# A change to a kernel

A Trainium2 kernel in raw Bass. Each change is traced through the code before it is run; then its result is given, and at the end why.

## The inputs

The reference program's inputs, by name, type and shape:

~~~text
x: float32 [8, 192, 48, 48]
L0_conv_in_proj_w: float32 [768, 192]
L0_conv_conv_w: float32 [384, 1, 3, 3]
L0_conv_conv_b: float32 [384]
L0_conv_x_proj_w: float32 [4, 44, 384]
L0_conv_dt_w: float32 [4, 384, 12]
L0_conv_dt_b: float32 [4, 384]
L0_conv_A_logs: float32 [1536, 16]
L0_conv_Ds: float32 [1536]
L0_conv_ln_w: float32 [384]
L0_conv_ln_b: float32 [384]
L0_conv_out_proj_w: float32 [192, 384]
L1_conv_w_qkv: float32 [576, 192]
L1_conv_b_qkv: float32 [576]
L1_conv_w_dw: float32 [576, 1, 3, 3]
L1_conv_b_dw: float32 [576]
L1_conv_w_proj: float32 [192, 192]
L1_conv_b_proj: float32 [192]
L1_conv_temperature: float32 [4, 1, 1]
~~~

## The kernel

This version passes the check below. Parts that the changes do not touch are left out, as marked.

~~~python
from contextlib import ExitStack
import numpy as np
import concourse.bass as bass
from concourse import mybir
F32 = mybir.dt.float32
BF16 = mybir.dt.bfloat16
ALU = mybir.AluOpType
ACT = mybir.ActivationFunctionType
ds = bass.ds
NB, C, H, W = 8, 192, 48, 48
L = H * W
CP = 96
CT = C // CP
DI = 384
J = DI // 128
K, N, R = 4, 16, 12
CH = 8 * W
NC = L // CH
HP = H + 2
PAD = HP * HP
JC = J * CH
HEADS, HD = 4, 48
PAIRS = HEADS // 2
MT = L // 128
QC = 2 * CH
QT = 6
GN_OPS = 21
LN65536 = 16.0 * float(np.log(2.0))
U = 0
DTS = U + 2 * J * L
DT0 = (64, 0, 96, 32)
ROWS = 4
ROWB = DTS + L
ROWC = ROWB + 2 * ROWS * CH
Y = ROWC + 2 * ROWS * CH
XS = Y + J * L
NH = 4
DEL, DU, DBU, HB = (XS + i * JC for i in (0, 2, 4, 8))
SCAN_END = HB + NH * JC
# ... lines 40 to 57 stand in the diff
Z = J * L
SQ = 0
XN0 = Y + J * L
PADS = PAD + 4
V = 0
XP2 = V + PAIRS * L
XN1 = XP2 + 3 * PADS
AREA = SCAN_END + 2 * JC
X = AREA - CT * L
VT = X - MT * PAIRS * 128
KZ = VT - PAIRS * L
Q = KZ - PAIRS * L
PB = Q - 4 * QC
XPAD = J * L
XF = XPAD + PADS + 8
WCUR = XF + CT * L
KS = XN1 + CT * L
SUMS = KS + 10 * MT
assert SUMS + 128 <= PB
assert XN0 + CT * L <= X and XN1 + CT * L <= Q and WCUR + CT * 128 <= PB and STG + 2 * L <= XS
assert XF >= XPAD + L and XPAD == XP2 + L
def build(nc, t, out):
    ctx = ExitStack()
    with ctx:
        def sb(name, shape, dt=F32):
            return ctx.enter_context(nc.sbuf_tensor(name, shape, dt))
        def sem(name):
            return ctx.enter_context(nc.semaphore(name))
        w_in = sb("w_in", [CP, CT, 2 * DI])
        w_xp = sb("w_xp", [128, J, 2, 128])
        w_dt = sb("w_dt", [128, K, DI])
        ident = sb("ident", [128, 128])
        a_neg = sb("a_neg", [128, J, K, N])
        d_skip = sb("d_skip", [128, J, K])
        d_sum = sb("d_sum", [128, J, 2])
        d_diag = sb("d_diag", [128, J, 128])
        w_cv = sb("w_cv", [128, J, 9])
        b_cv = sb("b_cv", [128, J])
        b_dt = sb("b_dt", [128, J, K])
        ln_w = sb("ln_w", [128, J])
        ln_b = sb("ln_b", [128, J])
        w_out = sb("w_out", [128, J, C])
        gmat = sb("gmat", [CP, CP])
        mean_m = sb("mean_m", [128, 128])
        w_qkv = sb("w_qkv", [CP, CT, QT * 128])
        b_qkv = sb("b_qkv", [128, QT])
        w_dw = sb("w_dw", [128, QT, 9])
# ... lines 105 to 172 left out
        stored = sem("stored")
# ... lines 174 to 185 left out
        xp_dv = sem("xp_dv")
# ... lines 187 to 191 left out
        scan = sem("scan")
        dbus = sem("dbus")
        carry = sem("carry")
        hcs = sem("hcs")
# ... lines 196 to 202 left out
        yev = sem("yev")
        dp_mm = sem("dp_mm")
        dp_rd = sem("dp_rd")
        dp_a = sem("dp_a")
        dp_v = sem("dp_v")
# ... lines 208 to 211 left out
        cen = sem("cen")
# ... lines 213 to 216 left out
        nrm = sem("nrm")
        gate = sem("gate")
        o_mm = sem("o_mm")
        x1s = sem("x1s")
# ... lines 221 to 241 left out
        x2s = sem("x2s")
# ... lines 243 to 258 left out
        def wait_stored(e, b):
            e.wait_ge(stored, b * 16 + 16)
# ... lines 261 to 264 left out
        def snap(e, v):
            return v if isinstance(v, int) else e.snap(v)
        def conv_taps(e, base, i, done, src, dst, w, bias):
            base = snap(e, base + 18 * i)
# ... lines 269 to 284 left out
        def copy_vt(e, b, p, g):
            n = (min(4 * g + 4, MT) - 4 * g) * 128
            e.wait_ge(vt_mm, b * 10 + (5 * p + g + 1))
            e.activation(vt[:, p, 4 * g:min(4 * g + 4, MT)],
                         ps[:, 3 + g % 2, 0:n].rearrange("p (m c) -> p m c", c=128), ACT.Copy).then_inc(vt_ev, 1)
# ... lines 290 to 293 left out
        def walk(e, body):
            for k in range(K):
                last, nxt = ((k - 1, NC - 1) if k else None), ((k + 1, 0) if k < K - 1 else None)
                body(k, 0, 0, last, (k, 1))
                with e.Fori(0, 2) as cc:
                    c = e.snap(2 * cc)
                    body(k, c + 1, 1, (k, c), (k, c + 2))
                    body(k, c + 2, 0, (k, c + 1), (k, c + 3))
                body(k, NC - 1, 1, (k, NC - 2), nxt)
        def pos(k, c):
            return c * CH if k < 2 else (NC - 1) * CH - c * CH
# ... lines 305 to 313 left out
        def y_chunk(k, c):
            if k % 2 == 0:
                return y_v[:, :, ds(pos(k, c), CH)]
            return y_v.rearrange("p j (h w) -> p j w h", h=H)[:, :, ds(c * 8 if k < 2 else (NC - 1) * 8 - c * 8, 8), :]
        def y_psum(k):
            p = ps[:, 5:8, 0:CH]
            return p if k % 2 == 0 else p.rearrange("p j (w h) -> p j w h", w=8)
        @block.sync
        def _(e):
# ... lines 323 to 333 left out
            def c_group(g, k, c, q):
                before = ROWS * ((q + 2) % 4) + ROWS
                e.wait_ge(hcp, g * NP + (NP * (q // 2) + sum(n < before for n in POOL_N)))
                alone(e)
                e.wait_ge(c_ps, g * ND + (ND * (q // 2) + sum(n < before for n in DVE_N)))
                row_group(g, k, c, q, N, row_c, c_in)
            def scan_rows(b):
                for o in range(2):
                    e.wait_ge(xp_dv, b * 12 + (6 * o + 8))
# ... lines 343 to 348 left out
                b_group(e.snap(b * 24), 0, 0, 0)
                def body(k, c, par, last, nxt):
                    g = e.snap(b * 24 + (c + k * NC))
                    for q in range(4):
                        if q < 3:
                            b_group(g, k, c, q + 1)
                        elif nxt:
                            if nxt[0] != k and nxt[0] == 1:
                                e.wait_ge(rows_out[1], b * 16 + 16)
                                alone(e)
                            b_group(g + 1, *nxt, 0)
                        c_group(g, k, c, q)
                walk(e, body)
            def image(b, nxt):
# ... lines 363 to 366 left out
                e.dma_start(xf, t["x"][ds(nxt, 1)].rearrange("o (t p) l -> p (o t) l", p=CP)).then_inc(x_in, 16)
                e.wait_ge(x2s, b * 12 + 16)
                e.dma_start(out[ds(b, 1)].rearrange("o (t p) l -> p (o t) l", p=CP), x_v).then_inc(stored, 16)
# ... lines 370 to 373 left out
            e.wait_ge(stored, (NB + 1) * 16)
        @block.tensor
        def _(e):
# ... lines 377 to 394 left out
                if j:
                    e.wait_ge(in_ev, 3 * j)
                in_proj_tile(j)
            def front(b):
                for o in range(2):
                    e.wait_ge(gel if o == 0 else uwh, b * 3 + 3)
                    alone(e)
                    with e.Fori(0, 3) as cc:
                        for s in range(2):
                            e.wait_ge(xp_ev, b * 12 + cc * 2 + (6 * o + s + 1))
                            e.wait_ge(xp_dv, b * 12 + cc * 2 + (6 * o + s + 1))
                            for j in range(J):
                                m = e.matmul(ps[:, 2 * o + s, 0:CH], w_xp[:, j, o],
                                             u_v[:, o, j, ds(cc * 2 * CH + s * CH, CH)], start=j == 0, stop=j == J - 1)
                            m.then_inc(xp_mm, 1)
            def scan_phase(b):
                def delta_tile(k, c, j, bank=0):
                    e.matmul(ps[:, bank, 0:CH], w_dt[:, k, j * 128:(j + 1) * 128], dts[:, ds(pos(k, c), CH)],
                             start=True, stop=True).then_inc(dp_mm, 1)
                for j in range(J):
                    delta_tile(0, 0, j, 2 + j)
                for q in range(GM):
                    n, bank = ct_group(q)
                    for i in range(n):
                        o, t = divmod(8 * q + i, MT)
                        m = e.matmul(ps[:, bank, 64 * i:64 * i + 64], stage[:, o, t * 128:(t + 1) * 128],
                                     ident[0:4 * N, 0:4 * N], is_transpose=True)
                    m.then_inc(ct_mm, 1)
                e.wait_ge(ct_cp, b * GM + GM)
                def turn(g, m):
                    n, at, tt = turn_at(m)
                    if tt == 0:
                        e.wait_ge(scan, g * 48 + (3 + 3 * n + 3))
                    e.wait_ge(turn_cp, g * NT + (NT + at))
                    for j in range(J):
                        i = e.matmul(ps[:, 0, j * 128:(j + 1) * 128], hb[:, n % NH, j, tt * 128:(tt + 1) * 128],
                                     ident[:], is_transpose=True)
                    i.then_inc(turn_mm, 1)
                def turned_sum(g, m):
                    n, at, tt = turn_at(m)
                    e.wait_ge(turn_cp, g * NT + (NT + at + 1))
                    for j in range(J):
                        i = e.matmul(ps[:, 5 + j, tt * 128:(tt + 1) * 128], ht[:, tt, j * 128:(j + 1) * 128], ident[:],
                                     start=False, stop=False)
                    i.then_inc(turn_sum, 1)
                def state_sum(g, i):
                    if i in POOL_N:
# ... lines 442 to 450 stand in the diff
                    for i in SUM_ORDER:
                        if SUM_AT[i] == m and i in POOL_N:
                            state_sum(g, i)
                    if turn_at(m):
                        turn(g, m)
                    if turn_at(m - 1):
                        turned_sum(g, m - 1)
                    for i in SUM_ORDER:
                        if SUM_AT[i] == m and i in DVE_N:
# ... lines 460 to 480 stand in the diff
                                e.matmul(ps[:, 5 + j, 0:CH], d_diag[:, j], u_v[:, 0, j, ds(pos(k, c), CH)],
                                         start=False, stop=False)
                            else:
                                e.matmul(y_psum(k)[:, j], ident[:], y_chunk(k, c)[:, j], start=False, stop=False)
                walk(e, body)
                g = e.snap(b * 24 + 23)
                slot(g, N)
                slot(g, N + 1)
            def back(b):
                alone(e)
                with e.Fori(0, 3) as cc:
                    for s in range(2):
                        e.wait_ge(cen, b * 6 + cc * 2 + (s + 1))
                        for j in range(J):
                            m = e.matmul(ps[:, 6 + s, 0:CH], mean_m[:], y_v[:, j, ds(cc * 2 * CH + s * CH, CH)],
                                         start=j == 0, stop=j == J - 1)
                        m.then_inc(mu_mm, 1)
                with e.Fori(0, 3) as cc:
                    for s in range(2):
                        e.wait_ge(sqs, b * 6 + cc * 2 + (s + 1))
                        e.wait_ge(nrm, b * 18 + cc * 6 + (3 * s + 3))
                        for j in range(J):
                            m = e.matmul(ps[:, s, 0:CH], mean_m[:], sq_v[:, j, ds(cc * 2 * CH + s * CH, CH)],
                                         start=j == 0, stop=j == J - 1)
                        m.then_inc(var_mm, 1)
                e.wait_ge(xnz, b * 2 + 2)
                e.wait_ge(cen, b * 6 + 8)
                alone(e)
                with e.Fori(0, 3) as cc:
                    for s in range(2):
                        for j in range(J):
                            e.wait_ge(z_ge, b * 18 + cc * 6 + (3 * s + j + 1))
                            for k in range(CT):
                                m = e.matmul(ps[:, 2 + 3 * s + j, 0:CH], w_in[:, k, DI + j * 128:DI + (j + 1) * 128],
                                             xn0[:, k, ds(cc * 2 * CH + s * CH, CH)], start=k == 0, stop=k == CT - 1)
                            m.then_inc(z_mm, 1)
                e.wait_ge(z_ge, b * 18 + 24)
                alone(e)
                with e.Fori(0, 3) as cc:
                    for s in range(2):
                        e.wait_ge(gate, b * 18 + cc * 6 + (3 * s + 3))
                        for h in range(CT):
                            e.wait_ge(x1s, b * 12 + cc * 4 + (2 * s + h + 1))
                            for j in range(J):
                                m = e.matmul(ps[0:CP, 2 * s + h, 0:CH], w_out[:, j, h * CP:(h + 1) * CP],
                                             y_v[:, j, ds(cc * 2 * CH + s * CH, CH)], start=j == 0, stop=j == J - 1)
                            m.then_inc(o_mm, 1)
            def attention(b):
# ... lines 529 to 565 left out
                for p in range(PAIRS):
                    if p == 0:
# ... lines 568 to 573 left out
                        for c in range(NC):
# ... lines 575 to 579 left out
                    else:
                        e.wait_ge(ex, (b * 6 + 3) * 36 + 3)
                        group_sum(b + 1, 0, 0)
                        for c in range(NC):
# ... lines 584 to 604 left out
                    for c in range(3):
                        turn = e.snap(b * 6 + (c + 3 * p))
                        base = e.snap(turn * 36)
# ... lines 608 to 625 left out
                                             pb[:, w % 4, s * CH:(s + 1) * CH], start=m == 0, stop=m == MT - 1)
                            i.then_inc(pv, 1)
                        if p == 1:
                            e.wait_ge(ex, base + 3)
                            in_proj_tile(b * 3 + c + 3)
                        scores(0)
                        for m in range(MT):
                            if m + 1 < MT:
                                scores(m + 1)
                            values(2 * m)
                            values(2 * m + 1)
                e.wait_ge(o_ev, b * 6 + 7)
                row_sum(1, 0)
                row_sum(1, 1)
                for c in range(NC):
                    if c + 2 < NC:
                        row_sum(1, c + 2)
                    e.wait_ge(on, b * 12 + (6 + c + 1))
                    for h in range(CT):
                        e.wait_ge(x2s, b * 12 + (2 * c + h + 1))
                        for p in range(PAIRS):
                            m = e.matmul(ps[0:CP, 4 + 2 * (c % 2) + h, 0:CH], w_pr[:, p, h * CP:(h + 1) * CP],
                                         q_v[:, p, c * CH:(c + 1) * CH], start=p == 0, stop=p == PAIRS - 1)
                        m.then_inc(p_mm, 1)
            with e.Fori(0, NB) as b:
                for i, f in enumerate((front, scan_phase, back, attention)):
                    if i == 1:
                        wait_stored(e, b)
                        alone(e)
                    f(b)
                    barrier(e, b, i)
        @block.vector
        def _(e):
            e.memset(ones[:], 1.0).then_inc(prepared, 1)
            e.memset(eps5[:], 1e-5).then_inc(prepared, 1)
            e.memset(ntiny[:], -1e-24).then_inc(prepared, 1)
            e.memset(stiny[:], 65536e-24).then_inc(prepared, 1)
            e.memset(ln_shift[:], 0.5 * LN65536).then_inc(prepared, 1)
            e.wait_ge(consts, 16 * len(loads))
            e.memset(zeros[:], 0.0).then_inc(prepared, 1)
            e.scalar_tensor_tensor(out=t_neg[:], in0=t_all[:], scalar=-1.0, in1=t_all[:],
                                   op0=ALU.mult, op1=ALU.min).then_inc(prepared, 1)
            e.tensor_tensor(d_sum[:], d_skip[:, :, 0:2], d_skip[:, :, 2:4], ALU.add).then_inc(prepared, 1)
            e.wait_ge(prepared, 8)
            e.tensor_tensor(d_sum[:, :, 0], d_sum[:, :, 0], d_sum[:, :, 1], ALU.add).then_inc(prepared, 1)
            e.wait_ge(prepared, 9)
            for j in range(J):
                e.tensor_scalar(d_diag[:, j], ident[:], d_sum[:, j, 0:1], None, ALU.mult).then_inc(prepared, 1)
            e.wait_ge(exp_a, 1)
            e.tensor_scalar(a_neg[:], a_neg[:], -1.0, None, ALU.mult).then_inc(prepared, 1)
            for s, v in ((xp_dv, 2), (scan, 3), (hcs, 1), (yev, 1), (cen, 2), (x1s, 4), (x2s, 4), (nrm, 6), (stored, 16),
                         (turn_mm, NT), (turn_cp, NT), (turn_sum, NT)):
                e.sem_inc(s, v)
            e.wait_ge(prepared, 13)
            def channel_stats(x):
                for k in range(CT):
                    for i in range(6):
                        e.bn_stats(gst[:, k, i], x[:, k, i * CH:(i + 1) * CH]).then_inc(gn_v, 1)
            def groupnorm(b, q, x, xn):
                g = snap(e, (b * 2 + q) * GN_OPS)
                e.wait_ge(gn_v, g + 12)
                alone(e)
                for k in range(CT):
                    e.bn_aggr(gmv[:, k], gst[:, k].rearrange("p a c -> p (a c)")).then_inc(gn_v, 1)
                e.wait_ge(gn_v, g + 14)
                e.wait_ge(gn_p, b * 4 + (2 * q + 1))
                e.tensor_tensor(gdm[:], gmv[:, :, 0], ps[0:CP, 5, 0:CT], ALU.subtract).then_inc(gn_v, 1)
                e.tensor_copy(gmean[:], ps[0:CP, 5, 0:CT]).then_inc(gn_v, 1)
                e.wait_ge(gn_v, g + 16)
                e.tensor_tensor(gd2[:], gdm[:], gdm[:], ALU.mult).then_inc(gn_v, 1)
                e.wait_ge(gn_v, g + 17)
                e.tensor_tensor(gq[:], gd2[:], gmv[:, :, 1], ALU.add).then_inc(gn_v, 1)
                e.wait_ge(gn_a, b * 4 + (2 * q + 2))
                e.scalar_tensor_tensor(out=gnb[:, q], in0=gmean[:], scalar=-1.0, in1=grs[:, q],
                                       op0=ALU.mult, op1=ALU.mult).then_inc(gn_v, 1)
                e.wait_ge(gn_v, g + 19)
                for k in range(CT):
                    e.tensor_scalar(xn[:, k], x[:, k], grs[:, q, k:k + 1], gnb[:, q, k:k + 1],
                                    ALU.mult, ALU.add).then_inc(gn_v, 1)
            def conv_tiles(b):
                e.wait_ge(pad0, b + 1)
                for j in range(J):
                    e.wait_ge(in_ev, b * 9 + (3 * j + 3))
                    conv_taps(e, b * 54, j, conv, xpad, u_v[:, 0, j], w_cv, b_cv)
            e.wait_ge(x_in, 16)
            channel_stats(xf)
            groupnorm(0, 0, xf, xf)
            conv_tiles(0)
            def front(b):
                o, u = column_copy(e, b, 0)
                e.tensor_copy(o, u).then_inc(uwh, 1)
                for o in range(2):
                    alone(e)
                    with e.Fori(0, 3) as cc:
                        for s in range(2):
                            m = e.snap(b * 12 + cc * 2 + (6 * o + s))
                            e.wait_ge(xp_mm, m + 1)
                            e.tensor_copy(stage[:, o, ds(cc * 2 * CH + s * CH, CH)],
                                          ps[0:4 * N, 2 * o + s, 0:CH]).then_inc(xp_dv, 1)
            def scan_phase(b):
                def delta(g, par, j, bank=1):
                    e.wait_ge(dp_a, g * 9 + SOFT_N["ln", j])
                    e.scalar_tensor_tensor(out=dlt[:, par, j], in0=dlt[:, par, j], scalar=0.0, in1=ps[:, bank, 0:CH],
                                           op0=ALU.max, op1=ALU.add).then_inc(dp_v, 1)
                for q in range(GM):
                    n, bank = ct_group(q)
                    e.wait_ge(ct_mm, b * GM + (q + 1))
                    for a in range(2):
                        m = e.tensor_copy(c_t[:, 8 * q:8 * q + n, N * a:N * a + N],
                                          ps[:, bank, 0:64 * n].rearrange("p (t r) -> p t r", r=4 * N)
                                          [:, :, 2 * N * a + N:2 * N * a + 2 * N])
                    m.then_inc(ct_cp, 1)
                for j in range(J):
                    delta(e.snap(b * 24), 0, j, 2 + j)
                def body(k, c, par, last, nxt):
                    g = e.snap(b * 24 + (c + k * NC))
                    g16, g48, gd = e.snap(g * 16), e.snap(g * 48), e.snap(g * ND)
                    for i in range(N):
# ... lines 744 to 746 left out
                        if free in TURN_N:
                            e.wait_ge(turn_mm, g * NT + ((NT, 0)[before] + 3 * TURN_N.index(free) + 3))
                        else:
                            e.wait_ge(ysum, g * NS + ((NS, 0)[before] + SUM_ORDER.index(free) + 1))
                        for j in range(J):
                            e.wait_ge(da, g48 + (3 * i + j + 1))
                            e.tensor_tensor_scan(rev(hb[:, i % NH, j], k), rev(ps[:, 2 + j, 0:CH], k),
                                                 rev(dbu[:, i % NH, j], k), hst[:, i, j:j + 1],
                                                 ALU.mult, ALU.add).then_inc(scan, 1)
                        if i == 0 and last:
# ... lines 757 to 759 left out
                        if nxt and i in LN_AT:
                            delta(g + 1, 1 - par, LN_AT[i])
                def times_c(g, i):
                    if i not in DVE_N:
                        return
                    d = DVE_N.index(i)
                    e.wait_ge(scan, g * 48 + (3 + 3 * i + 3))
                    e.wait_ge(c_ps, g * ND + (ND + d + 1))
                    e.wait_ge(carry, g * 16 + (N + i + 1))
                    e.tensor_tensor(hb[:, i % NH], hb[:, i % NH], ps[:, 1:2, 0:CH].broadcast_to([128, J, CH]),
                                    ALU.mult).then_inc(hcs, 1)
                walk(e, body)
                times_c(e.snap(b * 24 + 23), N - 1)
            def back(b):
                alone(e)
                with e.Fori(0, 3) as cc:
                    for s in range(2):
                        o = y_v[:, :, ds(cc * 2 * CH + s * CH, CH)]
                        e.wait_ge(mu_mm, b * 6 + cc * 2 + (s + 1))
                        e.tensor_tensor(o, o, ps[:, 6 + s:7 + s, 0:CH].broadcast_to([128, J, CH]),
                                        ALU.subtract).then_inc(cen, 1)
                e.wait_ge(cen, b * 6 + 8)
                alone(e)
                with e.Fori(0, 3) as cc:
                    for s in range(2):
                        e.wait_ge(rsd, b * 12 + cc * 4 + (2 * s + 2))
                        for j in range(J):
                            o = y_v[:, j, ds(cc * 2 * CH + s * CH, CH)]
                            e.scalar_tensor_tensor(out=o, in0=o, scalar=ln_w[:, j:j + 1], in1=ps[:, s, 0:CH],
                                                   op0=ALU.mult, op1=ALU.mult).then_inc(nrm, 1)
                e.wait_ge(nrm, b * 18 + 24)
# ... lines 791 to 801 left out
                with e.Fori(0, 3) as cc:
                    for s in range(2):
                        for h in range(CT):
                            xo = x_v[:, h, ds(cc * 2 * CH + s * CH, CH)]
                            e.wait_ge(o_mm, b * 12 + cc * 4 + (2 * s + h + 1))
                            e.tensor_tensor(xo, xo, ps[0:CP, 2 * s + h, 0:CH], ALU.add).then_inc(x1s, 1)
                        for h in range(CT):
                            e.wait_ge(x1s, b * 12 + cc * 4 + (2 * s + h + 5))
                            e.bn_stats(gst[:, h, ds(cc * 2 + s, 1)].rearrange("p a c -> p (a c)"),
                                       x_v[:, h, ds(cc * 2 * CH + s * CH, CH)]).then_inc(gn_v, 1)
            def attention(b):
# ... lines 813 to 823 left out
                def newton_k(p):
                    n = e.snap(b * 8 + 4 * p)
# ... lines 826 to 851 left out
                for c in range(NC):
# ... lines 853 to 859 left out
                for c in range(NC):
                    if c in (1, 2):
                        divide(1, c + 3)
                    for h in range(CT):
                        xo = x_v[:, h, c * CH:(c + 1) * CH]
                        e.wait_ge(p_mm, b * 12 + (2 * c + h + 1))
                        e.scalar_tensor_tensor(out=xo, in0=ps[0:CP, 4 + 2 * (c % 2) + h, 0:CH], scalar=b_pr[:, h:h + 1],
                                               in1=xo, op0=ALU.add, op1=ALU.add).then_inc(x2s, 1)
# ... lines 868 to 875 left out
        def _(e):
            e.wait_ge(consts, 16 * len(loads))
            e.activation(a_neg[:], a_neg[:], ACT.Exp).then_inc(exp_a, 1)
            for s, v in ((z_ge, 6), (qk_ev, 2), (ex, 3), (o_ev, 1), (xp_ev, 2), (c_ps, ND)):
                e.sem_inc(s, v)
            e.wait_ge(prepared, 13)
            def group_std(b, q):
                e.wait_ge(gn_p, b * 4 + (2 * q + 2))
                e.activation(glog[:], ps[0:CP, 5, 8:8 + CT], ACT.Ln, bias=eps5[0:CP]).then_inc(gn_a, 1)
                e.wait_ge(gn_a, b * 4 + (2 * q + 1))
                e.activation(grs[:, q], glog[:], ACT.Exp, scale=-0.5).then_inc(gn_a, 1)
            def pad_tile(n):
                for q in range(3):
                    e.wait_ge(in_mm, n * 3 + (q + 1))
                    e.activation(xpad[:, 16 * q + 1:16 * q + 17, 1:1 + W].rearrange("p (a h) w -> p a h w", a=2),
                                 ps[:, 2 * q:2 * q + 2, 0:CH].rearrange("p a (h w) -> p a h w", w=W),
                                 ACT.Copy).then_inc(in_ev, 1)
            e.preload_act_table_set("natural_log_exp_and_others")
            group_std(0, 0)
            for j in range(J):
                if j:
                    wait_conv(e, 0, j - 1)
                pad_tile(j)
            def front(b):
                alone(e)
                e.preload_act_table_set("gelu_and_others")
                for j in range(J):
                    wait_conv(e, b, j)
                    e.activation(u_v[:, 0, j], u_v[:, 0, j], ACT.Gelu).then_inc(gel, 1)
                o, u = column_copy(e, b, 2)
                e.activation(o, u, ACT.Copy).then_inc(uwh, 1)
                for o in range(2):
                    with e.Fori(0, 3) as cc:
                        for s in range(2):
                            q = 2 * o + s
                            at = cc * 2 * CH + s * CH
                            e.wait_ge(xp_mm, b * 12 + cc * 2 + (6 * o + s + 1))
                            e.activation(dts[64 - 64 * o:128 - 64 * o, ds(at, CH)], ps[64:128, q, 0:CH],
                                         ACT.Copy).then_inc(xp_ev, 1)
            def scan_phase(b):
                def softplus(g, par, k, op, j, bank=1):
                    x, y = dlt[:, par, j], du[:, par, j]
                    if op == "x":
                        e.wait_ge(dp_mm, g * 3 + (j + 1))
                        e.activation(x, ps[:, bank, 0:CH], ACT.Identity, bias=b_dt[:, j, k:k + 1]).then_inc(dp_rd, 1)
                    elif op == "abs":
                        e.wait_ge(dp_rd, g * 3 + (j + 1))
                        e.activation(y, x, ACT.Abs).then_inc(dp_a, 1)
                    elif op == "exp":
                        e.wait_ge(dp_a, g * 9 + SOFT_N["abs", j])
# ... lines 926 to 937 stand in the diff
                    e.activation(hst[:, i], src, ACT.Copy).then_inc(carry, 1)
                def c_copy(g, i, nxt):
# ... lines 940 to 948 stand in the diff
                    e.wait_ge(hcs, g * ND + (d + 1))
                    e.activation(ps[:, 1, 0:CH], row_c[:, q % 2, i % ROWS], ACT.Copy).then_inc(c_ps, 1)
                def turned_product(g, k, c, m):
                    n, at, tt = turn_at(m)
                    t = c * 3 if k < 2 else (NC - 1) * 3 - c * 3
                    e.wait_ge(turn_mm, g * NT + (NT + at + 1))
# ... lines 955 to 964 stand in the diff
                e.wait_ge(ct_cp, b * GM + GM)
                for j in range(J):
                    softplus(g0, 0, 0, "x", j, 2 + j)
                for i, op, j in SOFT:
                    softplus(g0, 0, 0, op, j, 2 + j)
                for o in range(2):
                    e.wait_ge(rows_out[o], b * 16 + 16)
                def body(k, c, par, last, nxt):
                    g = e.snap(b * 24 + (c + k * NC))
                    g16, g48 = e.snap(g * 16), e.snap(g * 48)
                    e.wait_ge(dp_v, g * 3 + 3)
                    for i in range(N):
                        if nxt and i == 3:
                            e.wait_ge(dbus, g16 + 8)
                        for j in range(J):
                            e.wait_ge(scan, g48 + (3 * i + j + 1))
                            e.activation(ps[:, 2 + j, 0:CH], dlt[:, par, j], ACT.Exp,
# ... lines 982 to 987 stand in the diff
                                turned_product(g, k, c, i - 1)
                        if i == 0 and last:
                            hold_state(*last, N - 1)
                            c_copy(g - 1, N - 1, None)
                        if i >= 1:
                            hold_state(k, c, i - 1)
                        if nxt and i in LN_AT:
                            softplus(g + 1, 1 - par, nxt[0], "ln", LN_AT[i])
# ... lines 996 to 1002 stand in the diff
                                    softplus(g + 1, 1 - par, nxt[0], op, j)
                walk(e, body)
                e.wait_ge(scan, b * 1152 + (1152 + 3))
                hold_state(K - 1, NC - 1, N - 1)
                g = e.snap(b * 24 + 23)
# ... lines 1008 to 1014 stand in the diff
                        e.wait_ge(cen, b * 6 + cc * 2 + (s + 3))
                        e.activation(sq_v[:, :, ds(cc * 2 * CH + s * CH, CH)], y_v[:, :, ds(cc * 2 * CH + s * CH, CH)],
                                     ACT.Square).then_inc(sqs, 1)
                with e.Fori(0, 3) as cc:
                    for s in range(2):
                        e.wait_ge(var_mm, b * 6 + cc * 2 + (s + 1))
                        e.activation(ps[:, s, 0:CH], ps[:, s, 0:CH], ACT.Ln, bias=eps5[:]).then_inc(rsd, 1)
                        e.wait_ge(rsd, b * 12 + cc * 4 + (2 * s + 1))
                        e.activation(ps[:, s, 0:CH], ps[:, s, 0:CH], ACT.Exp, scale=-0.5).then_inc(rsd, 1)
                e.preload_act_table_set("gelu_and_others")
                with e.Fori(0, 3) as cc:
                    for s in range(2):
                        for j in range(J):
                            e.wait_ge(z_mm, b * 18 + cc * 6 + (3 * s + j + 1))
                            e.activation(z_v[:, j, ds(cc * 2 * CH + s * CH, CH)], ps[:, 2 + 3 * s + j, 0:CH],
                                         ACT.Gelu).then_inc(z_ge, 1)
                e.preload_act_table_set("natural_log_exp_and_others")
            def attention(b):
                group_std(b, 1)
                def pad_qkv(i):
                    if i >= 3:
                        wait_cv2(e, b, i - 3)
                    alone(e)
                    with e.Fori(0, 3) as cc:
                        for s in range(2):
                            e.wait_ge(qk_mm, b * 36 + cc * 2 + (6 * i + s + 1))
                            e.activation(xp2[i % 3][:, ds(cc * 16 + (8 * s + 1), 8), 1:1 + W],
                                         ps[:, 6 + s, 0:CH].rearrange("p (h w) -> p h w", w=W),
                                         ACT.Identity, bias=b_qkv[:, i:i + 1]).then_inc(qk_ev, 1)
                def root(x, y, z, w, done, n):
                    e.activation(y, x, ACT.Relu, bias=ntiny[:]).then_inc(done, 1)
                    e.wait_ge(done, n + 1)
                    e.activation(z, y, ACT.Ln, scale=65536.0, bias=stiny[:]).then_inc(done, 1)
                    e.wait_ge(done, n + 2)
                    e.activation(w, z, ACT.Exp, scale=-0.5, bias=ln_shift[:]).then_inc(done, 1)
                def q_norm(p, c):
                    e.wait_ge(n_mm, b * 14 + (7 * p + c + 1))
                    s = ps[:, c % 2, 0:CH]
                    root(s, s, s, sqq[p][:, c * CH:(c + 1) * CH], n_ac,
                         b * 36 + (18 * p + 3 * c))
                def invert_sums(p, c):
                    s = ps[:, 6 - 4 * p + c % 2, 0:CH]
                    n = b * 24 + (12 * p + 2 * c)
                    e.wait_ge(r_mm, b * 12 + (6 * p + c + 1))
                    e.activation(s, s, ACT.Ln).then_inc(r_ac, 1)
                    e.wait_ge(r_ac, n + 1)
                    e.activation(s, s, ACT.Exp, scale=-1.0).then_inc(r_ac, 1)
# ... lines 1062 to 1064 left out
                for p in range(PAIRS):
                    if p == 0:
# ... lines 1067 to 1073 left out
                        for c in range(NC):
# ... lines 1075 to 1078 left out
                    else:
                        for c in range(NC):
# ... lines 1081 to 1094 left out
                    with e.Fori(0, 3) as c:
                        turn = e.snap(b * 6 + c + 3 * p)
                        base = e.snap(turn * 36)
# ... lines 1098 to 1108 left out
                        e.activation(q_v[:, p, ds(c * QC, QC)].rearrange("p (s l) -> p s l", s=2),
                                     ps[:, 6:8, 0:CH], ACT.Copy).then_inc(o_ev, 1)
                for c in range(NC):
# ... lines 1112 to 1120 left out
        def _(e):
# ... lines 1122 to 1131 left out
                e.tensor_tensor(w_cur, w_in[:, :, j * 128:(j + 1) * 128],
                                ones[0:CP, 0:1, None].broadcast_to([CP, CT, 128]), ALU.mult).then_inc(w_st, 1)
            def next_conv(b):
                alone(e)
                clear_border(xpad).then_inc(pad0, 1)
                for j in range(1, J):
                    e.wait_ge(in_ev, b * 9 + 3 * j)
                    stage_weights(j)
            stage_weights(0)
            next_conv(0)
            def front(b):
                o, u = column_copy(e, b, 1)
                e.tensor_tensor(o, u, ones[:, 0:1, None].broadcast_to([128, W, H]), ALU.mult).then_inc(uwh, 1)
            def scan_phase(b):
                def delta_u(g, par, k, c):
                    e.wait_ge(dp_v, g * 3 + 3)
                    e.tensor_tensor(du[:, par], dlt[:, par], u_v[:, k % 2, :, ds(pos(k, c), CH)], ALU.mult)\
                        .then_inc(dp_u, 1)
                g0 = e.snap(b * 24)
                delta_u(g0, 0, 0, 0)
                e.wait_ge(dp_u, g0 + 1)
                def delta_u_b(g, i, par):
                    q = i // ROWS
                    e.wait_ge(b_in[q % 2], g * 32 + (16 * (q // 2) + 16))
                    e.tensor_tensor(dbu[:, i % NH], du[:, par],
                                    row_b[:, q % 2, i % ROWS:i % ROWS + 1].broadcast_to([128, J, CH]),
                                    ALU.mult).then_inc(dbus, 1)
                def times_c(g, i):
                    q = i // ROWS
                    e.wait_ge(c_in[q % 2], g * 32 + (16 * (q // 2) + 16))
                    e.wait_ge(scan, g * 48 + (3 + 3 * i + 3))
                    e.wait_ge(carry, g * 16 + (N + i + 1))
                    e.tensor_tensor(hb[:, i % NH], hb[:, i % NH],
                                    row_c[:, q % 2, i % ROWS:i % ROWS + 1].broadcast_to([128, J, CH]),
                                    ALU.mult).then_inc(hcp, 1)
                for i in range(3):
                    delta_u_b(g0, i, 0)
                def body(k, c, par, last, nxt):
                    g = e.snap(b * 24 + (c + k * NC))
                    for i in range(N):
                        if i < N - 3 or nxt:
                            if i == N - 3:
                                e.wait_ge(dp_u, g + 2)
                            e.wait_ge(scan, g * 48 + (3 * i + 3))
                            if i < N - 3:
                                delta_u_b(g, i + 3, par)
                            else:
# ... lines 1179 to 1185 stand in the diff
                e.wait_ge(x_in, b * 32 + 32)
                alone(e)
                for k in range(CT):
                    e.tensor_scalar(xn0[:, k], x_v[:, k], grs[:, 0, k:k + 1], gnb[:, 0, k:k + 1],
                                    ALU.mult, ALU.add).then_inc(xnz, 1)
            def attention(b):
                alone(e)
                for v in xp2:
                    m = clear_border(v)
                m.then_inc(kclr, 1)
                e.tensor_tensor(sum_rows.rearrange("p (h c) -> p h c", h=2), ssel[:, :, None].broadcast_to([128, 2, 64]),
                                ones[:, 0:1, None].broadcast_to([128, 2, 64]), ALU.mult).then_inc(sums_in, 1)
                e.wait_ge(kclr, b + 1)
                wait_cv2(e, b, QT - 1)
                alone(e)
                stage_weights(0)
                e.wait_ge(n_mm, b * 14 + 14)
                e.wait_ge(vt_mm, b * 10 + 10)
                next_conv(b + 1)
            with e.Fori(0, NB) as b:
                for i, f in enumerate((front, scan_phase, back, attention)):
                    if i == 1:
                        wait_stored(e, b)
                        alone(e)
                    f(b)
                    barrier(e, b, i)
    return nc
def layouts(i):
    f = np.float32
    def col(a):
        return np.ascontiguousarray(np.moveaxis(a.reshape(J, 128, *a.shape[1:]), 0, 1))
    def heads(a, fill=0.0):
        o = np.full((QT * 128,) + a.shape[1:], fill, f)
        for s in range(3):
            for h in range(HEADS):
                at = ((h // 2) * 3 + (1, 2, 0)[s]) * 128 + 64 * (h % 2)
                o[at:at + HD] = a[s * C + h * HD:s * C + (h + 1) * HD]
        return o
    xp = i["L0_conv_x_proj_w"]
    w_xp = np.zeros((2, 128, DI), f)
    w_dt = np.zeros((K, 128, DI), f)
    for k in range(K):
        a = k // 2
        w_xp[k % 2, 32 * a:32 * a + 2 * N] = xp[k, R:]
        w_xp[k % 2, 64 + 32 * a:64 + 32 * a + R] = xp[k, :R]
        w_dt[k, DT0[k]:DT0[k] + R] = i["L0_conv_dt_w"][k].T
    b_dw = heads(i["L1_conv_b_dw"])
# ... lines 1233 to 1247 left out
    return {
# ... lines 1249 to 1252 left out
        "a_logs": np.transpose(i["L0_conv_A_logs"].reshape(K, J, 128, N), (2, 1, 0, 3)),
        "ds": np.transpose(i["L0_conv_Ds"].reshape(K, J, 128), (2, 1, 0)),
# ... lines 1255 to 1279 left out
~~~

## The check

Each version is built for the chip and then run in the instruction-level simulator with its race detector on. The run must end, and the outputs must be finite and agree with the reference within bounds. A version can fail by a data race, a semaphore race, a deadlock, NaN or inf, wrong values, a read of memory that it has not written, or a refusal by the build. The simulator fills memory that was never written with NaN and refuses most reads of bytes that still belong to an earlier tile.

## Change 1, to the kernel above

~~~diff
--- before.py
+++ after.py
@@ -40,18 +40,18 @@
 STG = Y
 HT = SCAN_END
 CT_T = HT + JC
-POOL_N = (0, 3, 8, 12)
+POOL_N = (0, 3, 6, 9)
 TURN_N = (1, 4, 7, 10, 13)
 DVE_N = tuple(i for i in range(N) if i not in POOL_N + TURN_N)
 NP, ND, NT = len(POOL_N), len(DVE_N), 3 * len(TURN_N)
-SUM_AT = {0: 3, 2: 4, 3: 6, 5: 7, 6: 8, 8: 11, 9: 12, 11: 13, 12: 15, 14: 16, 15: 17}
+SUM_AT = {0: 3, 2: 4, 3: 6, 5: 7, 6: 9, 8: 10, 9: 12, 11: 13, 12: 14, 14: 16, 15: 17}
 SUM_ORDER = tuple(sorted(SUM_AT, key=SUM_AT.get))
 NS = len(SUM_ORDER)
-ADD_AT = {5: 0, 9: 1, 14: 2}
-DELTA_AT = {1: 0, 2: 1, 4: 2}
-X_AT = {2: 0, 3: 1, 5: 2}
-SOFT = ((3, "abs", 0), (4, "exp", 0), (4, "abs", 1), (5, "ln", 0), (6, "exp", 1), (6, "abs", 2), (7, "exp", 2),
-        (8, "ln", 1), (9, "ln", 2))
+ADD_AT = {5: 0, 8: 1, 11: 2}
+DELTA_AT = {1: 0, 4: 1, 7: 2}
+X_AT = {2: 0, 5: 1, 8: 2}
+SOFT = ((3, "abs", 0), (4, "exp", 0), (5, "ln", 0), (6, "abs", 1), (7, "exp", 1), (8, "ln", 1),
+        (9, "abs", 2), (10, "exp", 2), (11, "ln", 2))
 SOFT_N = {(op, j): n + 1 for n, (i, op, j) in enumerate(SOFT)}
 LN_AT = {i: j for i, op, j in SOFT if op == "ln"}
 GM = 5
@@ -442,9 +442,9 @@
                         e.wait_ge(hcp, g * NP + (NP + POOL_N.index(i) + 1))
                     else:
                         e.wait_ge(hcs, g * ND + (1 + DVE_N.index(i) + 1))
-                    if i == 0:
-                        e.wait_ge(yev, g + 1)
                     for j in range(J):
+                        if i == 0:
+                            e.wait_ge(yev, g * 3 + (j + 1))
                         m = e.matmul(ps[:, 5 + j, 0:CH], ident[:], hb[:, i % NH, j], start=i == 0, stop=i == N - 1)
                     m.then_inc(ysum, 1)
                 def slot(g, m):
@@ -460,21 +460,15 @@
                             state_sum(g, i)
                 def body(k, c, par, last, nxt):
                     g = e.snap(b * 24 + (c + k * NC))
-                    g3, gd = e.snap(g * 3), e.snap(g * ND)
+                    gd = e.snap(g * ND)
                     for m in range(N):
                         j = DELTA_AT.get(m) if nxt else None
-                        if j == 0:
-                            e.wait_ge(hcs, gd + 1)
-                            delta_tile(*nxt, 0, 1)
+                        if j is not None:
+                            e.wait_ge(hcs, gd + (1, 2, 3)[j])
+                            delta_tile(*nxt, j, 1)
                         if m < 2 and last:
                             slot(g - 1, N + m)
                         slot(g, m)
-                        if j == 1:
-                            e.wait_ge(dp_rd, g3 + (3 + 1))
-                            delta_tile(*nxt, 1, 1)
-                        if j == 2:
-                            e.wait_ge(hcs, gd + (1 + DVE_N.index(2) + 1))
-                            delta_tile(*nxt, 2, 1)
                         if m in ADD_AT:
                             j = ADD_AT[m]
                             if k == 0:
@@ -926,12 +920,10 @@
                         e.activation(y, y, ACT.Exp, scale=-1.0).then_inc(dp_a, 1)
                     else:
                         e.wait_ge(dp_a, g * 9 + SOFT_N["exp", j])
-                        if bank == 1 and j == 0:
-                            e.wait_ge(dp_rd, g * 3 + 3)
-                        if bank == 1 and j == 1:
-                            e.wait_ge(hcs, g * ND + (1 + DVE_N.index(6) + 1 - ND))
+                        if bank == 1 and j < 2:
+                            e.wait_ge(dp_rd, g * 3 + (j + 2))
                         if bank == 1 and j == 2:
-                            e.wait_ge(dp_v, g * 3 + 2)
+                            e.wait_ge(hcs, g * ND + (1 + DVE_N.index(8) + 1 - ND))
                         e.activation(ps[:, bank, 0:CH], y, ACT.Ln, bias=1.0).then_inc(dp_a, 1)
                 def hold_state(k, c, i):
                     src = zeros[:] if isinstance(c, int) and c == NC - 1 else hb[:, i % NH, :, CH - 1 if k < 2 else 0]
@@ -940,9 +932,9 @@
                     if i not in DVE_N:
                         return
                     if nxt and i == 2:
-                        e.wait_ge(dp_rd, g * 3 + (3 + 2))
-                    if nxt and i in (5, 9):
-                        e.wait_ge(dp_v, g * 3 + (3 + (1 if i == 5 else 3)))
+                        e.wait_ge(dp_rd, g * 3 + (3 + 1))
+                    if nxt and i in (5, 8, 11):
+                        e.wait_ge(dp_v, g * 3 + (3 + (i - 2) // 3))
                     d = DVE_N.index(i)
                     q = i // ROWS
                     e.wait_ge(c_in[q % 2], g * 32 + (16 * (q // 2) + 16))
@@ -955,10 +947,10 @@
                     e.wait_ge(turn_sum, g * NT + (NT + at - 2))
                     e.activation(ht[:, tt], ps[:, 0, 0:CH], ACT.Copy,
                                  scale=c_t[:, ds(t + (k % 2 * MT + tt), 1), k // 2 * N + n]).then_inc(turn_cp, 1)
-                def store_y(g, k, c):
+                def store_y(g, k, c, j):
                     e.wait_ge(ysum, g * NS + 2 * NS)
                     e.wait_ge(turn_sum, g * NT + 2 * NT)
-                    e.activation(y_chunk(k, c), y_psum(k), ACT.Copy).then_inc(yev, 1)
+                    e.activation(y_chunk(k, c)[:, j], y_psum(k)[:, j], ACT.Copy).then_inc(yev, 1)
                 alone(e)
                 e.preload_act_table_set("natural_log_exp_and_others")
                 g0 = e.snap(b * 24)
@@ -982,6 +974,8 @@
                                          scale=a_neg[:, j, k, i:i + 1]).then_inc(da, 1)
                             if nxt and j == 0 and i in X_AT:
                                 softplus(g + 1, 1 - par, nxt[0], "x", X_AT[i])
+                            if j < 2 and i == 3 and last:
+                                store_y(g - 1, *last, j + 1)
                             if j == 1 and i < 2 and last:
                                 turned_product(g - 1, *last, N - 1 + i)
                             elif j == 1 and turn_at(i - 1):
@@ -996,7 +990,7 @@
                         if i >= 1:
                             c_copy(g, i - 1, nxt)
                         if i == 2 and last:
-                            store_y(g - 1, *last)
+                            store_y(g - 1, *last, 0)
                         if nxt:
                             for at, op, j in SOFT:
                                 if at == i and op != "ln":
@@ -1008,7 +1002,8 @@
                 c_copy(g, N - 1, None)
                 turned_product(g, K - 1, NC - 1, N - 1)
                 turned_product(g, K - 1, NC - 1, N)
-                store_y(g, K - 1, NC - 1)
+                for j in range(J):
+                    store_y(g, K - 1, NC - 1, j)
             def back(b):
                 with e.Fori(0, 3) as cc:
                     for s in range(2):
@@ -1179,7 +1174,7 @@
                                 delta_u_b(g + 1, i + 3 - N, 1 - par)
                         if i in POOL_N:
                             times_c(g, i)
-                        if nxt and i == 10:
+                        if nxt and i == 12:
                             delta_u(g + 1, 1 - par, *nxt)
                 walk(e, body)
             def back(b):
~~~

### Trace

1. The hunks in order.
 - Constants: `POOL_N` becomes (0, 3, 6, 9). `SUM_AT`, `ADD_AT`, `DELTA_AT`, `X_AT` and `SOFT` are rescheduled.
 - Tensor `state_sum`: one wait on `yev` becomes a wait per `j`, value `g * 3 + (j + 1)`, before each matmul into banks 5 to 7.
 - Tensor `body`: all three delta tiles into bank 1 are issued before the slot, each behind `hcs`.
 - Scalar `softplus` "ln": new `dp_rd` and `hcs` waits around bank 1.
 - Scalar `c_copy`: new `dp_rd`/`dp_v` thresholds at i = 2, 8, 11.
 - Scalar `store_y`: stores one `j` and increments `yev` once per call. Calls sit at i = 2 (j 0) and at i = 3 (j 1 and 2), with a loop over J at the end.
 - Pool: `delta_u` moves from i = 10 to 12.

2. Constants. `TURN_N` = (1, 4, 7, 10, 13) is unchanged, so `DVE_N` = (2, 5, 8, 11, 12, 14, 15), with ND = 7 and NP = 4 as before. The keys of `SUM_AT` are 0, 2, 3, 5, 6, 8, 9, 11, 12, 14, 15: eleven keys, exactly the union of `POOL_N` and `DVE_N`. The values 3, 4, 6, 7, 9, 10, 12, 13, 14, 16, 17 are distinct, so NS = 11 and no lookup fails. `LN_AT` = {5: 0, 8: 1, 11: 2}, and `DVE_N.index(8)` = 2. All tables close.

3. Bank 1, middle trip. Is a delta tile written over a row of C that the Vector engine still reads?
 - `hcs` starts at 1 by `(hcs, 1)`. Tile 0 at m = 1 waits `gd + 1`, meaning all products of earlier chunks.
 - "x" 0 reads it at i = 2. `c_copy(g, 2)` waits `dp_rd` at 3(g+1)+1, after that read, then fills bank 1. Product 2 raises `hcs` to gd + 2.
 - Tile 1 at m = 4 waits `gd + 2`. "x" 1 reads at i = 5. "ln" 0 waits `dp_rd` at (g+1)*3 + 2, so it writes bank 1 after that read. The Vector `delta` at i = 5 reads it and raises `dp_v`.
 - `c_copy(g, 5)` waits `dp_v` at 3(g+1)+1, since (5 − 2)//3 = 1. Product 5 gives `hcs` gd + 3, which tile 2 at m = 7 waits for.
 - "x" 2 reads at i = 8, "ln" 1 waits `dp_rd` +3, and `c_copy(g, 8)` waits `dp_v` +2. Product 8 gives gd + 4.
 - "ln" 2 runs with g+1 and waits (g+1)*7 + 1 + 2 + 1 − 7 = 7g + 4. That is product 8, and `c_copy(g, 11)` waits `dp_v` +3.
 The chain is complete; bank 1 has one user at a time.

4. Softplus counts. `SOFT` holds nine entries per chunk in i order, and `SOFT_N` numbers them in that order. Within iteration i the "ln" call precedes the loop for the other ops, but no i holds both kinds, so the numbers match completion: abs0, exp0, ln0, abs1 and so on. In the prologue "x" runs for every j in banks 2 to 4, then `SOFT` runs with `bank` = 2 + j, so the bank 1 waits are skipped. This closes.

5. Pool `delta_u` at i = 12. It waits `dp_v` for all three tiles of g + 1; the third comes from "ln" 2 and Vector `delta` at i = 11. At i = 13 the Pool waits `dp_u` for g + 2 before `delta_u_b(g + 1, 0, ...)`. The instruction is issued at 12, before that wait at 13. No cycle appears here.

6. Operands of the split store. `y_chunk(k, c)[:, j]` and `y_psum(k)[:, j]` are, for odd k, a [128, 8, 48] view of SBUF and the matching view of PSUM bank 5 + j. ScalarE may read PSUM and write SBUF in fp32. Legal.

7. `yev`. Who gives it its start value? The Vector prologue reads `for s, v in ((xp_dv, 2), (scan, 3), (hcs, 1), (yev, 1), ...): e.sem_inc(s, v)`, and no hunk touches that line. Could a left-out line add more? In the passing version the wait was `yev >= g + 1` with one increment per chunk, so at g = 1 it needed 2 = 1 + the store of chunk 0. A start of 3 there would have let the sum of chunk 1 with `start=True` overwrite banks 5 to 7 before that store. The passing code is therefore consistent with a start of exactly 1.

8. The new counting from 1. At g = 0, i = 0, issued at m = 3 because `SUM_AT[0]` = 3:
 - j = 0: wait `yev >= 1`; the value is 1, so it passes and the matmul into bank 5 issues.
 - j = 1: wait `yev >= 2`; the value is 1.
 - j = 2 would need 3.
 The other increments come only from `store_y`, three per chunk. Can one arrive in time? The first call is `store_y(g - 1, *last, 0)`, guarded by `i == 2 and last`. `last` is None for k = 0, c = 0, so it belongs to chunk 1 and stores chunk 0. It waits `ysum, g * NS + 2 * NS` with g = 0, i.e. 22.

9. Does `ysum` reach 22 without the blocked Tensor instruction? Printed `ysum` increments come from `m.then_inc(ysum, 1)` in `state_sum`, after all three matmuls. The thresholds `(NS, 0)[before]` in the Vector wait imply a start of NS = 11; the line that sets it is left out. Reaching 22 then needs all eleven sums of chunk 0, of which state 0 is the first in `SUM_ORDER`. The Tensor queue stands at the wait inside that very sum.

10. The other engines. The Vector engine must wait for the release of the `hb` slot of state 0 through `ysum` before reusing it, and Scalar follows the scans through `e.wait_ge(scan, ...)`. They run a few states and stop. None can produce `yev`: its only later producer lies behind chunk 0's sums. The cycle is Tensor waiting on `yev` 2, the store waiting on `ysum`, and `ysum` waiting on Tensor.

11. Would a surplus appear later? Even for general g the same holds: with start 1, chunk g's j = 1 needs 3g + 2, while all previous stores give only 3g + 1. The intended offset is three increments, one per bank, but the semaphore starts with one. The error is independent of timing.

12. Anything earlier? Before m = 3 of chunk 0 the Tensor engine issues the delta tile at m = 1 (`hcs >= 1`, met) and `turn` for state 1, neither altered badly by steps 3 and 4. No conflict precedes the stall on the printed lines.

13. Weighing. Rescheduled bank 1 traffic, tables and the Pool move all close. The split of `yev` into three increments per chunk lacks the matching start value of 3, so the first image's first state sum blocks on its second bank on every schedule. The forecast is a hang.

Verdict before the run: it deadlocks (chance of passing: 3 in 100).

### Result

The version deadlocked.

~~~text
DeadlockException: Deadlock detected!
simulate(): machine quiescent with 10 timeline(s) still parked — deadlock:
  Core 0: PE waits for ACT, ACT waits for PE.
  The program has branches, so an instruction said to be still to come may never run.
  Core 0: PE is stuck at I-2974 (Matmult, kernel.py:448): yev (Sem139) is 1 and must be >= 2. ACT I-18831 (Activation, kernel.py:953) would add 1, but comes 191 instructions after I-18414, where ACT is stuck; 47 more instructions would add to it.
  Core 0: ACT is stuck at I-18414 (RegisterAlu, just before kernel.py:948): turn_mm (Sem136) is 16 and must be >= 17. PE I-2959 (Matmult, kernel.py:430) adds 1 on each pass of its loop, and PE is stuck in that loop at I-2974; 239 more instructions would add to it.
  Core 0: DVE is stuck at I-10629 (RegisterAlu, just before kernel.py:747): ysum (Sem133) is 11 and must be >= 12. PE I-2978 (Matmult, kernel.py:448) would add 1, but comes 2 instructions after I-2974, where PE is stuck; 175 more instructions would add to it.
  Core 0: PL is stuck at I-27640 (TensorTensor, kernel.py:1159): carry (Sem130) is 19 and must be >= 20. ACT I-18337 (Activation, kernel.py:930) adds 1 on each pass of its loop, and ACT is stuck in that loop at I-18414; 255 more instructions would add to it.
  Core 0: SP is stuck at I-147 (EventSemaphore, just before kernel.py:328): dbus (Sem129) is 15 and must be >= 16. PL I-27598 (TensorTensor, kernel.py:1151) adds 1 on each pass of its loop, an
~~~

## Trying a fix

Steps 7 to 11 found this fault. PE, at `kernel.py:448` with `yev` 1 against 2, is at the `j` = 1 matmul of chunk 0's first sum. A repair that keeps the change's thresholds must supply three starting credits, one per bank, so `(yev, 1)` becomes `(yev, 3)`.

~~~diff
--- before.py
+++ after.py
@@ -668,5 +668,5 @@
             e.wait_ge(exp_a, 1)
             e.tensor_scalar(a_neg[:], a_neg[:], -1.0, None, ALU.mult).then_inc(prepared, 1)
-            for s, v in ((xp_dv, 2), (scan, 3), (hcs, 1), (yev, 1), (cen, 2), (x1s, 4), (x2s, 4), (nrm, 6), (stored, 16),
+            for s, v in ((xp_dv, 2), (scan, 3), (hcs, 1), (yev, 3), (cen, 2), (x1s, 4), (x2s, 4), (nrm, 6), (stored, 16),
                          (turn_mm, NT), (turn_cp, NT), (turn_sum, NT)):
                 e.sem_inc(s, v)
~~~

With a start of 3, bank `j` of chunk g waits for exactly 3(g − 1) + j + 1 stores: the previous chunk's store of that bank. At chunk 0 all three waits pass. The stores at i = 2 and 3 need only sums and turns that Tensor issues before its m = 3. The remaining risk is a left-out user of `yev`, or a fault in the rescheduled bank 1 traffic that the stall hid; the printed waits there close. Chance of passing: 88 in 100.

The patched version passed the check.

The run confirms the cure: with three starting credits the simulator ends and the outputs agree (the patched version was not run on a chip). The patch adds no order beyond the change's own wait per bank, and the change is kept whole. The forecast's doubt about left-out users of `yev` and the bank 1 traffic is settled for this check only; no run tested the other hunks alone.

## Why change 1 failed

The rule is in the code: for `yev`, whose last threshold in the first chunk is the increments that one chunk gives and where no store can come before it, the start value must equal those increments. Before the change that was one per chunk, against `yev >= g + 1`, so `(yev, 1)` let chunk 0 pass and held every later chunk for its predecessor's store; the change made it three.

A chip would hang too: the semaphore wait cannot be met, which the Trainium skill lists as a cause of hangs (not run).

The trace in hindsight. Step 8 decided it, and steps 9 and 10 showed why no store can come. Step 10's "its only later producer lies behind chunk 0's sums" holds, but the cycle it closes with is not the one that formed. Scalar does not reach the store's wait on `ysum`; it stops earlier, on `turn_mm` 17, which Tensor raises only after the blocked sum.

Step 12 holds. In slot 3, `slot` issues the sum of state 0, a `POOL_N` state, ahead of `turn` and `turned_sum`, and `turn_mm` at 16, one above its start NT = 15, shows that one `turn` of state 1 came before the stall.

Steps 7 and 9 inferred start values, the latter because the line that sets it is left out; the message's `yev` 1 and `ysum` 11 agree with both. The patched version's pass supports the bank 1 chain of step 3, for the simulator only.

To carry over. When one store and its wait are split into several increments per chunk, recount the semaphore's start value as well: where no store can come before the first chunk's waits, the last of their thresholds must be met by it alone, and a larger start would let a later chunk's sum overtake a store.
